# A change to a kernel

A Trainium2 kernel in raw Bass. Each change is traced through the code before it is run; then its result is given, and at the end why.

## The inputs

The reference program's inputs, by name, type and shape:

~~~text
x: float32 [4, 1024, 256]
ctx_1024: float32 [4, 77, 256]
L0_ffn_gate_w: float32 [16, 256]
L0_ffn_gate_b: float32 [16]
L0_ffn_We1: float32 [16, 256, 128]
L0_ffn_be1: float32 [16, 128]
L0_ffn_We2: float32 [16, 128, 256]
L0_ffn_be2: float32 [16, 256]
L0_ffn_We3: float32 [16, 256, 128]
L0_ffn_be3: float32 [16, 128]
L0_ffn_ws1: float32 [256, 256]
L0_ffn_bs1: float32 [256]
L0_ffn_ws2: float32 [256, 256]
L0_ffn_bs2: float32 [256]
L0_ffn_ws3: float32 [256, 256]
L0_ffn_bs3: float32 [256]
~~~

## The kernel

This version passes the check below. Parts that the changes do not touch are left out, as marked.

~~~python
import concourse.bass as bass
from concourse import mybir
ALU = mybir.AluOpType
ACT = mybir.ActivationFunctionType
AX = mybir.AxisListType
F32 = mybir.dt.float32
BF16 = mybir.dt.bfloat16
I32 = mybir.dt.int32
P = 128
QUAD = 32
B, S, D = 4, 1024, 256
CTX = 77
KC = D // P
CH = S // QUAD
W = CH + 1
# ... lines 16 to 21 stand in the diff
G = 4
I = 128
MS = 2
SLOT_TILES = (2 * TOK + E * (P - 1)) // P
SPARE_TILES = 16
RG = TOK + P
ROW = D + 2
WD = D + 2
# ... lines 30 to 40 stand in the diff
    def ps(name, shape, dt=F32):
        return nc.alloc_psum_tensor(name, shape, dt)
    def sem(name):
        return nc.alloc_semaphore(name)
    cost_skew = nc.dram_tensor("cost_skew", (P, NT * W), F32, kind="Internal").ap()
    mask_skew = nc.dram_tensor("mask_skew", (P, NT * CH), BF16, kind="Internal").ap()
# ... lines 47 to 54 left out
    def place(name, shape, dt=F32, at=None):
        cursor = top if at is None else at
        off = cursor[0]
        cursor[0] = off + size(shape, dt)
        assert cursor[0] <= nc.sbuf_usable_end, (name, cursor[0])
        return nc.alloc_sbuf_tensor_at(name, shape, dt, offset=off)
    ident = place("ident", [P, P])
# ... lines 62 to 77 left out
    sw2 = place("sw2", [P, MS, D])
# ... lines 79 to 83 left out
    before = place("before", [P, P], BF16)
    onesb = place("onesb", [P, P], BF16)
# ... lines 86 to 88 left out
    wt = place("wt", [P, 2, TILES])
    etab = place("etab", [P, SLOT_TILES], I32)
    first_row = place("first_row", [P, E])
    fill_row = place("fill_row", [P, E], I32)
# ... lines 93 to 100 stand in the diff
    R = place("R", [P, NT + 1, W])
    m_at = top[0]
    M = place("M", [P, NT, W])
# ... lines 104 to 116 left out
    ctxT = place("ctxT", [P, KC, B, CTX])
    front_end = top[0]
    aa_row = place("aa_row", [P, CTX])
    ctx_parts = place("ctx_parts", [CTX, 3, B, XW], BF16)
# ... lines 121 to 126 stand in the diff
    cursor = [r_at]
    mask = place("mask", [P, NT, CH], BF16, at=cursor)
    maskU = place("maskU", [P, CTX, CH], BF16, at=cursor)
    maskT = place("maskT", [CTX, P, CH], BF16, at=[m_at])
    cursor = [low]
    oh = place("oh", [P, 2, TILES, E], at=cursor)
    orig = place("orig", [P, TILES, E], at=cursor)
    ohb = place("ohb", [P, TILES, E], BF16, at=cursor)
    score, t1, t2, t3 = (place(n, [P, GT, E], at=cursor) for n in ("score", "t1", "t2", "t3"))
    gs, gk, gp = (place(n, [P, GT, G], at=cursor) for n in ("gs", "gk", "gp"))
    r1, r2 = (place(n, [P, GT], at=cursor) for n in ("r1", "r2"))
    slotf = place("slotf", [P, 2, GT], at=cursor)
    te, tend, one_e, jump = (place(n, [P, E], at=cursor) for n in ("te", "tend", "one_e", "jump"))
    assert cursor[0] <= r_at
    jumps = place("jumps", [P, SLOT_TILES, E], at=[low])
    cursor = [r_at]
# ... lines 143 to 149 stand in the diff
    sg = place("sg", [P, 2, P], at=cursor)
    hgT = place("hgT", [P, 2, P], at=cursor)
    rowtab = place("rowtab", [P, SLOT_TILES], I32, at=cursor)
    rowf = place("rowf", [P, SLOT_TILES], at=cursor)
    cursor = [m_at + size([CTX, P, CH], BF16)]
# ... lines 155 to 159 left out
    silu = place("silu", [P, 2, MS, 512], at=cursor)
    assert cursor[0] <= front_end, (cursor[0], front_end)
    b2 = place("b2", [P, E, WD], at=[prev_at])
    cursor = [stage_at]
# ... lines 164 to 168 left out
    psT = [[ps(f"psT{h}{c}", [P, 4, P]) for c in range(KC)] for h in range(2)]
    psD = [ps(f"psD{h}", [P, 4, P]) for h in range(2)]
    psC = [ps(f"psC{i}", [P, 512]) for i in range(2)]
    psA = [psC[c][:, 0:B * CTX] for c in range(KC)]
    psM = psD[1][:, :, :].rearrange("p a b -> p (a b)")[:, 0:B * CTX]
    psS = psC[0][:, 384:384 + CTX]
    psG = psC[0][:, 464:464 + E]
    psW = psD[0][:, 0, 0:KC * E].rearrange("p (c e) -> p c e", c=KC)
    psQ = psC[1][0:CTX, 0:B * E].rearrange("i (b e) -> i b e", b=B)
# ... lines 178 to 187 stand in the diff
    def live(i, c):
        return not isinstance(i, int) or 0 <= 8 * i + c < SLOT_TILES
    def head(i, c):
# ... lines 191 to 207 left out
    const_ready = sem("const_ready")
    pool_step = sem("pool_step")
# ... lines 210 to 222 left out
    turned = sem("turned")
    xT_act = sem("xT_act")
    dist_ready = sem("dist_ready")
# ... lines 226 to 231 stand in the diff
    cost_out = sem("cost_out")
    cost_in = [sem(f"cost_in{part}") for part in range(len(PARTS))]
    mask_ready = sem("mask_ready")
    mask_out = sem("mask_out")
    mask_in = sem("mask_in")
    mask_turned = sem("mask_turned")
# ... lines 238 to 242 left out
    x2_ready = sem("x2_ready")
# ... lines 244 to 260 left out
    ranked = sem("ranked")
    routed = sem("routed")
    weighed = sem("weighed")
# ... lines 264 to 269 stand in the diff
    ctx_gate_read = sem("ctx_gate_read")
    nat_turned = sem("nat_turned")
    nat_copied = sem("nat_copied")
# ... lines 273 to 278 left out
    act_ready = sem("act_ready")
    z_ready = sem("z_ready")
    z_used = sem("z_used")
# ... lines 282 to 300 left out
    bs2_loaded = sem("bs2_loaded")
# ... lines 302 to 306 left out
    with nc.Block() as block:
        @block.sync
        def _(sp):
# ... lines 310 to 318 left out
            for part, (lo, hi) in enumerate(PARTS):
# ... lines 320 to 325 left out
                sp.wait_ge(cost_out, 16 * B * (part + 1))
                if hi == CTX:
                    hi = NT
                sp.dma_start(cst[:, lo:hi, :].rearrange("p t w -> p (t w)"), cost_skew[:, lo * W:hi * W]
                             ).then_inc(cost_in[part], 16)
# ... lines 331 to 340 left out
            sp.dma_start(sw3[:, :, :], ws3.rearrange("(c p) i -> p c i", p=P)).then_inc(shared_small, 16)
            sp.dma_start(sw2[:, :, :], ws2.rearrange("(c p) d -> p c d", p=P)).then_inc(shared_small, 16)
            with nc.allow_non_contiguous_dma(reason="two columns of biases"):
# ... lines 344 to 349 stand in the diff
            sp.wait_ge(turned, 8)
# ... lines 351 to 368 stand in the diff
                sp.reg_load(sp_row[e % 4], fill_row[0:1, e:e + 1])
                at = sp.snap(sp_row[e % 4], min_val=e * RG, max_val=e * RG + TOK)
                sp.dma_start(slot_rows[bass.ds(at, P), :], fill[:, :]).then_inc(filled, 16)
            sp.wait_ge(h_ready, 2 * 4)
            sp.dma_start(b2[:, :, 0:D], be2.partition_broadcast(P)).then_inc(biases_loaded, 16)
            def load_slots(i, u):
                sp.reg_load(sp_row[u], rowtab[0:1, bass.ds(4 * i + u, 1)])
                at = sp.snap(sp_row[u], min_val=0, max_val=E * RG + (SPARE_TILES - 1) * P)
                sp.dma_start(xs[:, u, :], slot_rows[bass.ds(at, P), :]).then_inc(xs_loaded[u], 16)
# ... lines 378 to 384 left out
            sp.wait_ge(scattered, 16 * 2 * TILES)
# ... lines 386 to 392 left out
            for u in range(8):
                sp.wait_ge(res_out[u], 16 * len(range(u, SLOT_TILES, 8)))
# ... lines 395 to 405 left out
        def _(pool):
            pool.memset(zeros[:, :], 0.0).then_inc(zeros_ready, 1)
            pool.memset(ident[:, :], 0.0).then_inc(pool_step, 1)
            pool.memset(ones[:, :], 1.0)
            pool.memset(tiny[:, :], 1e-30).then_inc(fill_ready, 1)
            pool.memset(mean_w[:, :], 1.0 / D).then_inc(const_ready, 1)
# ... lines 412 to 420 stand in the diff
            pool.affine_select(out=low_e[:, :, :], in_=low_e[:, :, :], compare_op=ALU.is_gt, fill=0.0, base=0,
# ... lines 422 to 438 stand in the diff
            pool.iota(fill[:, D:ROW], [[1, 2]], base=DUMP, channel_multiplier=1,
                      allow_small_or_imprecise_dtypes=True).then_inc(fill_ready, 1)
            pool.wait_ge(ctx_loaded, 16)
# ... lines 442 to 444 left out
            pool.tensor_tensor(ctx_rest[:, :, :], ctx_rest[:, :, :], ctx_parts[:, 0, :, 0:D],
                               ALU.subtract).then_inc(split_step, 1)
# ... lines 447 to 449 left out
            pool.tensor_tensor(ctx_rest[:, :, :], ctx_rest[:, :, :], ctx_parts[:, 1, :, 0:D],
                               ALU.subtract).then_inc(split_step, 1)
# ... lines 452 to 454 left out
            pool.wait_ge(ctx_gate_read, 1)
# ... lines 456 to 458 left out
            for part in range(2):
                pool.wait_ge(split_step, 6 + 2 * part)
                pool.tensor_tensor(left, left, ctx_parts[:, part, :, D:XW], ALU.subtract).then_inc(split_step, 1)
                pool.wait_ge(split_step, 7 + 2 * part)
                ins = pool.tensor_copy(ctx_parts[:, part + 1, :, D:XW], left)
# ... lines 464 to 469 stand in the diff
                for w in range(2):
                    pool.indirect_dma_start(
                        out=slot_rows, out_offset=bass.IndirectOffsetOnAxis(ap=slot[:, w, T:T + 1], axis=0),
                        in_=stage[:, T, :], in_offset=None).then_inc(scattered, 16)
            def send(i, u):
                pool.wait_ge(y_read, 8 * i + u + 1)
                pool.sem_inc(passed, 1)
# ... lines 477 to 486 left out
        def _(act):
# ... lines 488 to 496 left out
            def copy_turned(n):
# ... lines 498 to 500 left out
                for c in range(KC):
                    ins = act.activation(xT[:, n % 2, c, :, :], psT[n % 2][c][:, :, :], ACT.Copy)
                ins.then_inc(xT_act, 1)
            def inverse_std(h):
                s = slice(CH // 2 * h, CH // 2 * (h + 1))
                act.wait_ge(var_ready, h + 1)
                act.activation(sm[:, 3, s], sm[:, 2, s], ACT.Ln).then_inc(log_ready, 1)
                act.wait_ge(log_ready, h + 1)
                act.activation(sm[:, 1, s], sm[:, 3, s], ACT.Exp, scale=-0.5).then_inc(std_ready, 1)
            def scaled(n):
                act.wait_ge(dist_ready, n + 1)
                act.wait_ge(norm_ready, n // 4 + 1)
                for k in range(4 * n, 4 * n + 4):
                    ins = act.activation(cost[:, :, 1 + k], psD[n % 2][:, k % 4, 0:CTX], ACT.Identity,
                                         scale=sm[:, 1, k:k + 1], bias=sm[:, 9, k:k + 1])
                ins.then_inc(dist_act, 1)
            copy_turned(0)
            act.wait_ge(gate_turned, 1)
            act.activation(gwT[:, :, :], psW, ACT.Copy).then_inc(gate_ready, 1)
            copy_turned(1)
            act.wait_ge(aa_spread, 1)
            act.activation(aa_row[:, :], psS, ACT.Copy).then_inc(row_ready, 1)
# ... lines 523 to 535 stand in the diff
            act.wait_ge(ctx_gated, 1)
            act.wait_ge(split_step, 5)
            act.activation(ctx_sb[:, :, 0:E], psQ, ACT.Copy, scale=-0.5).then_inc(ctx_gate_read, 1)
            for n in range(8):
# ... lines 540 to 542 left out
                for c in range(KC):
                    ins = act.activation(xT[:, n % 2, c, :, :], psT[n % 2][c][:, :, :], ACT.Copy)
# ... lines 545 to 550 stand in the diff
                    src = psT[q // 2][q % 2][0:CTX, :, :].rearrange("p a b -> p (a b)").bitcast(BF16)
                    src = src.rearrange("i (k p) -> i p k", k=8)
                    ins = act.activation(maskT[:, QUAD * b:QUAD * b + QUAD, 8 * q:8 * q + 8],
                                         src[:, QUAD * b:QUAD * b + QUAD, :], ACT.Copy)
                ins.then_inc(maskT_act, 1)
            act.wait_ge(const_ready, CONSTS)
            act.activation(stage[:, :, D:D + 1], ids[:, :].unsqueeze(2), ACT.Copy).then_inc(ids_staged, 1)
            def turned2(n):
                act.wait_ge(x2_turned, n + 1)
                lo = n % 2 * 2 * P
                act.activation(x2T[:, n // 2, :, lo:lo + 2 * P],
                               psD[0][:, :, :].rearrange("p (c u) t -> p c (u t)", c=KC),
                               ACT.Copy).then_inc(x2T_ready, 1)
            def stage_tile(T):
                act.activation(stage[:, T, 0:D], xk[:, T, 0:D], ACT.Identity, scale=sm[:, 1, T:T + 1],
                               bias=sm[:, 4, T:T + 1]).then_inc(staged, 1)
            def exponentials(g):
                act.wait_ge(shifted, g + 1)
                act.activation(orig[:, GT * g:GT * g + GT, :], t1[:, :, :], ACT.Exp).then_inc(expd, 1)
# ... lines 570 to 624 left out
        def _(pe):
# ... lines 626 to 648 left out
            def warm_up(n):
                for _ in range(n):
                    pe.matmul(psT[1][1][:, :, :].rearrange("p a b -> p (a b)"), onesb[:, :],
                              onesb[:, :].unsqueeze(1).to_broadcast([P, 4, P]), start=True, stop=True)
# ... lines 653 to 691 left out
            mm.then_inc(ctx_gated, 1)
            def turn_nat(n):
                if n >= 2:
                    pe.wait_ge(nat_copied, n - 1)
                for c in range(KC):
                    for k in range(4):
                        mm = pe.transpose(psT[n % 2][c][:, k, :], xk[:, 4 * n + k, c * P:(c + 1) * P], ident[:, :])
                mm.then_inc(nat_turned, 1)
            def gate(n):
                pe.wait_ge(nat_copied, n + 1)
                for k in range(4):
                    for c in range(KC):
                        mm = pe.matmul(psL[:, 4 * n + k, :], xT[:, n % 2, c, k, :], gwT[:, c, :],
                                       start=(c == 0), stop=(c == KC - 1))
                mm.then_inc(x_gated, 1)
# ... lines 707 to 710 left out
            for n in range(8):
                turn_nat(n)
# ... lines 713 to 723 stand in the diff
                    mm = pe.transpose(dst[:, k * P:(k + 1) * P], maskU[:, :, 8 * q + k], identb[:, :])
                mm.then_inc(mask_turned, 1)
            def gather(T):
                if T % GT == 0:
                    pe.wait_ge(maskT_ready, T // GT + 1)
                    pe.wait_ge(maskT_act, T // GT + 1)
                if T >= 2:
                    pe.wait_ge(x2_ready, T - 1)
                b, j = T // 8, T % 8
                lhs = maskT[:, 32 * b + 4 * j:32 * b + 4 * j + 4, :].rearrange("i p k -> i (p k)")
                for part in range(3):
                    mm = pe.matmul(psC[T % 2][:, 0:XW], lhs, ctx_parts[:, part, b, :], start=(part == 0), stop=(part == 2))
                mm.then_inc(gathered, 1)
            def turn2(n):
                pe.wait_ge(staged, 2 * n + 2)
                if n:
                    pe.wait_ge(x2T_ready, n)
                else:
                    pe.wait_ge(x_gate_ready, 1)
                for u in range(2):
                    for c in range(KC):
                        mm = pe.transpose(psD[0][:, 2 * c + u, :], stage[:, 2 * n + u, c * P:(c + 1) * P], ident[:, :])
                mm.then_inc(x2_turned, 1)
            def ranks(g):
                pe.wait_ge(oh_ready, g + 1)
                out_ = psR[:, GT * g:GT * g + GT, :]
                pe.matmul(out_, before[:, :], ohb[:, GT * g:GT * g + GT, :], start=True, stop=False)
                pe.matmul(out_, onesb[:, :], base_e[:, :].unsqueeze(1).to_broadcast([P, GT, E]), start=False, stop=False)
                if g:
                    pe.matmul(out_, onesb[:, :], prevb[:, g, :].unsqueeze(1).to_broadcast([P, GT, E]),
                              start=False, stop=False)
                for t in range(GT - 1):
                    later = GT - 1 - t
                    mm = pe.matmul(psR[:, GT * g + t + 1:GT * g + GT, :], onesb[:, :],
                                   ohb[:, GT * g + t, :].unsqueeze(1).to_broadcast([P, later, E]),
# ... lines 759 to 772 stand in the diff
                                       x2T[:, g, c, :], start=(c == 0), stop=(c == KC - 1))
                mm.then_inc(h_ready, 1)
# ... lines 775 to 807 stand in the diff
                    gather(n + 2)
# ... lines 809 to 826 stand in the diff
            pe.wait_ge(x2T_ready, TILES // 2)
            for g in range(TILES // GT - 1, EARLY):
                shared_h(g, 0)
                shared_z(g - 1)
# ... lines 831 to 833 left out
            def pe_step_of(i, c):
                q = 8 * i + c
                if live(i, c + 1):
# ... lines 837 to 840 left out
                    for k in range(KC):
                        mm = pe.transpose(psX[r % 2][:, k * P:(k + 1) * P], xs[:, r % 4, k * P:(k + 1) * P], ident[:, :])
                    mm.then_inc(x_turned, 1)
# ... lines 844 to 873 left out
        def _(dve):
            done = [0]
            def link(ins):
                done[0] += 1
                ins.then_inc(dve_step, 1)
                dve.wait_ge(dve_step, done[0])
            def start(ins):
                done[0] += 1
                ins.then_inc(dve_step, 1)
            def settle():
                dve.wait_ge(dve_step, done[0])
# ... lines 885 to 897 left out
            def statistics(g):
                dve.wait_ge(x_loaded[g], 16)
                for k in range(8 * g, 8 * g + 8):
                    ins = dve.bn_stats(stats[:, k, :], xc[:, k, :])
                start(ins)
# ... lines 903 to 908 left out
            def norms(h):
# ... lines 910 to 914 left out
                dve.tensor_tensor(sm[:, 9, s], sm[:, 6, s], t, ALU.mult).then_inc(norm_ready, 1)
            def squared(n):
                dve.wait_ge(dist_ready, n + 1)
                dve.wait_ge(norm_ready, n // 4 + 1)
                for k in range(4 * n, 4 * n + 4):
                    ins = dve.tensor_scalar(cost[:, :, 1 + k], psD[n % 2][:, k % 4, 0:CTX], sm[:, 1, k:k + 1],
                                            sm[:, 9, k:k + 1], ALU.mult, ALU.add)
                ins.then_inc(dist_dve, 1)
            dve.wait_ge(const_ready, 2)
            dve.tensor_copy(identb[:, :], ident[:, :]).then_inc(parts_ready, 1)
# ... lines 925 to 933 left out
            for c in range(KC):
                dve.tensor_tensor(ctxT[:, c, :, :].rearrange("p b i -> p (b i)"), psM,
                                  ctxT[:, c, :, :].rearrange("p b i -> p (b i)"), ALU.subtract).then_inc(ctxT_ready, 1)
# ... lines 937 to 945 stand in the diff
            squared(3)
            norms(1)
# ... lines 948 to 950 left out
            dve.wait_ge(dist_act, 4)
            dve.wait_ge(row_ready, 1)
# ... lines 953 to 964 stand in the diff
                dve.scalar_tensor_tensor(out=c, in0=d, scalar=1.5, in1=r, op0=ALU.add,
                                         op1=ALU.mult).then_inc(cost_ready[part], 1)
# ... lines 967 to 973 left out
            dve.tensor_tensor(gwT[:, :, :], gwT[:, :, :], psG.unsqueeze(1).to_broadcast([P, KC, E]),
                              ALU.subtract).then_inc(gate_centred, 1)
            dve.wait_ge(pads_zeroed, 16 * ((NT + 15) // 16))
# ... lines 977 to 982 left out
            for t in range(NT):
                for part, (lo, _) in enumerate(PARTS):
                    if t == lo:
                        dve.wait_ge(cost_in[part], 16)
# ... lines 987 to 1011 left out
            for t in range(NT - 1, -1, -1):
# ... lines 1013 to 1017 left out
                if t:
                    dve.stream_shuffle(A[:, t, CH:W], V[:, t, 0:1], left)
                    start(dve.scalar_tensor_tensor(out=A[:, t, 0:CH], in0=cst[:, t, 0:CH], scalar=0.5,
                                                   in1=V[:, t, 0:CH], op0=ALU.mult, op1=ALU.is_lt))
# ... lines 1022 to 1028 stand in the diff
                for q in (0, 2):
                    src = psT[q // 2][q % 2][0:CTX, :, :].rearrange("p a b -> p (a b)").bitcast(BF16)
                    src = src.rearrange("i (k p) -> i p k", k=8)
                    ins = dve.tensor_copy(maskT[:, QUAD * b:QUAD * b + QUAD, 8 * q:8 * q + 8],
                                          src[:, QUAD * b:QUAD * b + QUAD, :])
                ins.then_inc(maskT_ready, 1)
            def x2_stats(T):
                dve.wait_ge(x2_ready, T + 1)
                return dve.bn_stats(stats[:, T, :], xk[:, T, 0:D])
            def take(*Ts):
                for T in Ts:
                    if T >= TILES:
                        continue
                    dve.wait_ge(gathered, T + 1)
                    dve.tensor_tensor(xk[:, T, :], psC[T % 2][:, 0:XW], xk[:, T, :], ALU.add).then_inc(x2_ready, 1)
                    if T % GT:
                        x2_stats(T - 1)
            def shared_act(g):
                for m in range(MS):
                    dve.wait_ge(silu_ready, 2 * g + m + 1)
                    dve.scalar_tensor_tensor(out=silu[:, g % 2, m, :],
                                             in0=psT[m][1][:, :, :].rearrange("p a b -> p (a b)"),
# ... lines 1051 to 1069 stand in the diff
                return a[:, :, :].rearrange("p t e -> p (t e)")
            def select(g):
                s = slice(GT * g, GT * g + GT)
                po = orig[:, s, :]
                HE = GT * E
# ... lines 1075 to 1080 left out
                hi, lo = (line(a)[:, 0:HE // 2] for a in (t1, t2))
# ... lines 1082 to 1084 left out
                gsf, gkf, gpf = (line(a) for a in (gs, gk, gp))
                dve.tensor_tensor(gsf, hi2[:, :, 0], hi2[:, :, 1], ALU.max)
                dve.tensor_tensor(gkf, hi2[:, :, 0], hi2[:, :, 1], ALU.min)
                link(dve.tensor_tensor(gpf, lo2[:, :, 0], lo2[:, :, 1], ALU.max))
                link(dve.tensor_tensor(gkf, gkf, gpf, ALU.max))
                link(dve.tensor_tensor(gsf, gsf, gkf, ALU.add))
# ... lines 1091 to 1109 stand in the diff
                    link(dve.tensor_tensor(t1[:, :, :], t3[:, :, :], over_e(r1[:, :]), ALU.is_equal))
                    link(dve.tensor_tensor(t1[:, :, :], t1[:, :, :], rev, ALU.mult))
                    link(dve.tensor_reduce(r1[:, :], t1[:, :, :], AX.X, ALU.max))
                    link(dve.tensor_tensor(oh[:, w, s, :], t1[:, :, :], over_e(r1[:, :]), ALU.is_equal))
                    if w == 0:
# ... lines 1115 to 1137 stand in the diff
                dve.wait_ge(ranked, g + 1)
                link(dve.tensor_tensor(prod_s[:, :, :, :], psR[:, s, :].unsqueeze(1).to_broadcast(two), oh[:, :, s, :],
                                       ALU.mult))
                link(dve.tensor_reduce(slotf[:, :, :], prod_s[:, :, :, :], AX.X, ALU.add))
                if g == 0:
                    dve.wait_ge(ids_staged, 1)
                dve.tensor_copy(stage[:, s, D + 1:ROW], slotf[:, 0, :].unsqueeze(2))
                dve.tensor_copy(slot[:, :, s], slotf[:, :, :]).then_inc(routed, 1)
            dve.wait_ge(shared_small, 96)
            dve.wait_ge(const_ready, CONSTS)
# ... lines 1148 to 1150 left out
            for g in range(TILES // GT):
                s = slice(GT * g, GT * g + GT)
                n = GT * (g + 1)
# ... lines 1154 to 1165 stand in the diff
                dve.tensor_tensor(sm[:, 4, s], sm[:, 0, s], sm[:, 1, s], ALU.mult).then_inc(norm2_ready, 1)
# ... lines 1167 to 1204 stand in the diff
            link(dve.tensor_tensor(rowf[:, :], rowf[:, :], tile_row[:, :], ALU.add))
            dve.tensor_copy(rowtab[:, :], rowf[:, :]).then_inc(etab_ready, 1)
            shared_add(TILES // GT - 1)
# ... lines 1208 to 1211 left out
            def dve_step_of(i, c):
# ... lines 1213 to 1221 left out
                if live(i, c + 1):
# ... lines 1223 to 1226 left out
                    dve.tensor_copy(w_now[:, (c + 1) % 2, 0, :], w13f[:, bass.ds(e, 2 * I)]).then_inc(w_dve, 1)
# ... lines 1228 to 1277 left out
~~~

## The check

Each version is built for the chip and then run in the instruction-level simulator with its race detector on. The run must end, and the outputs must be finite and agree with the reference within bounds. A version can fail by a data race, a semaphore race, a deadlock, NaN or inf, wrong values, a read of memory that it has not written, or a refusal by the build. The simulator fills memory that was never written with NaN and refuses most reads of bytes that still belong to an earlier tile.

## Change 1, to the kernel above

~~~diff
--- before.py
+++ after.py
@@ -16,6 +16,8 @@
 CUT = 16
 PARTS = ((0, CUT), (CUT, 40), (40, CTX))
 NT = CTX + QUAD - 1
+MASK_CUTS = (72, 36, 12, 0)
+MASK_HALF = 36
 TILES = B * S // P
 TOK = B * S
 E = 16
@@ -30,11 +32,12 @@
 XW = D + E
 DUMP = 2 * TOK
 BIG = 1e30
+TINY = 1.2e-38
 EPS = 1e-5
 ROUND = 1.5 * 2.0 ** 23
 GT = 8
 EARLY = 6
-CONSTS = 11
+CONSTS = 9
 def build(nc, x, ctx, gate_w, gate_b, we1, be1, we2, be2, we3, be3, ws1, bs1, ws2, bs2, ws3, bs3, out):
     def sb(name, shape, dt=F32):
         return nc.alloc_sbuf_tensor(name, shape, dt)
@@ -93,8 +96,7 @@
     idx = place("idx", [P, 8], I32)
     low_e = place("low_e", [P, G, G])
     rev_e = place("rev_e", [P, E])
-    tile_no = place("tile_no", [P, SLOT_TILES])
-    tile_row = place("tile_row", [P, SLOT_TILES])
+    bs2_rows = place("bs2_rows", [P, D], BF16)
     low = top[0]
     cost = place("cost", [P, CTX, W])
     r_at = top[0]
@@ -121,6 +123,11 @@
     root = place("root", [P, CTX, W], at=[v_at])
     inv = place("inv", [P, CTX, W], at=[f_at])
     rest = place("rest", [P, CTX, W], at=[cst_at])
+    cursor = [low]
+    bs2b = place("bs2b", [P, D], at=cursor)
+    minus = place("minus", [P, P], BF16, at=cursor)
+    bs2_part = place("bs2_part", [P, 2, D], BF16, at=cursor)
+    assert cursor[0] <= r_at
     zeros = place("zeros", [P, W * 16], at=[m_at])
     ctx_sq = place("ctx_sq", [P, KC, B, CTX], at=[m_at + 4096])
     gw = place("gw", [E, D], at=[m_at + 8192])
@@ -143,7 +150,8 @@
     prod_s, prod_w = (place(n, [P, 2, GT, E], at=cursor) for n in ("prod_s", "prod_w"))
     passed_e = place("passed_e", [P, SLOT_TILES, E], at=cursor)
     tmp = place("tmp", [P, 512], at=cursor)
-    bs2b = place("bs2b", [P, D], at=cursor)
+    tile_no = place("tile_no", [P, SLOT_TILES], at=cursor)
+    tile_row = place("tile_row", [P, SLOT_TILES], at=cursor)
     w_now = place("w_now", [P, 2, KC, 2 * I], at=cursor)
     assert cursor[0] <= m_at
     cursor = [m_at]
@@ -178,10 +186,13 @@
     psL = psD[0][:, :, :].rearrange("p a b -> p (a b)").rearrange("p (t e) -> p t e", e=E)
     psR = psD[1][:, :, :].rearrange("p a b -> p (a b)").rearrange("p (t e) -> p t e", e=E)
     psN = psC[0][:, 0:E]
+    psB = psC[1][:, 0:D]
     psX = [psD[h][:, 0:2, :].rearrange("p a b -> p (a b)") for h in range(2)]
     psH = [psT[0][h][:, 0:2, :].rearrange("p a b -> p (a b)") for h in range(2)]
     psY = [psT[1][h][:, 0:2, :].rearrange("p a b -> p (a b)") for h in range(2)]
-    psZ = [psT[1][j][:, :, :].rearrange("p a b -> p (a b)") for j in range(2)]
+    psZ = [[psT[1][j][:, :, :].rearrange("p a b -> p (a b)") for j in range(2)], [psC[j][:, :] for j in range(2)]]
+    def z_bank(g, j):
+        return psZ[0 if g < 2 else 1][j]
     w13f = w13[:, :, :, :].rearrange("p c e i -> p (c e i)")
     w2f = w2[:, :, :].rearrange("p e d -> p (e d)")
     b2f = b2[:, :, :].rearrange("p e d -> p (e d)")
@@ -226,6 +237,7 @@
     dist_act = sem("dist_act")
     dist_dve = sem("dist_dve")
     clipped = sem("clipped")
+    rectified = sem("rectified")
     logged = sem("logged")
     inverted = sem("inverted")
     cost_ready = [sem(f"cost_ready{part}") for part in range(len(PARTS))]
@@ -264,6 +276,12 @@
     totals_ready = sem("totals_ready")
     fill_rows_ready = sem("fill_rows_ready")
     ids_staged = sem("ids_staged")
+    tables_ready = sem("tables_ready")
+    minus_ready = sem("minus_ready")
+    bs2_zeroed = sem("bs2_zeroed")
+    bs2_step = sem("bs2_step")
+    bs2_left = sem("bs2_left")
+    bs2_split = sem("bs2_split")
     gate_mean = sem("gate_mean")
     gate_centred = sem("gate_centred")
     ctx_gated = sem("ctx_gated")
@@ -344,6 +362,7 @@
                 sp.dma_start(sb1[:, :], bs1.rearrange("(m p) -> p m", p=P)).then_inc(shared_small, 16)
                 sp.dma_start(sb3[:, :], bs3.rearrange("(m p) -> p m", p=P)).then_inc(shared_small, 16)
             sp.dma_start(gb[:, :], gate_b.partition_broadcast(P)).then_inc(shared_small, 16)
+            sp.dma_start(bs2b[:, :], bs2.partition_broadcast(P)).then_inc(bs2_loaded, 16)
             sp.wait_ge(fill_ready, 3)
             for n in range(SPARE_TILES):
                 sp.dma_start(slot_rows[E * RG + n * P:E * RG + (n + 1) * P, :], fill[:, :]).then_inc(spare_filled, 16)
@@ -351,18 +370,20 @@
             sp.wait_ge(var_ready, 2)
             for g in range(4):
                 sp.dma_start(xk[:, 8 * g:8 * g + 8, 0:D], xn_dram[:, 8 * g:8 * g + 8, :]).then_inc(x_nat, 16)
-            for part, (lo, hi) in enumerate(((NT // 2, NT), (0, NT // 2))):
+            def read_rows(lo, hi):
+                for b in range(B):
+                    src = bass.AP(tensor=mask_skew.tensor, offset=(b * QUAD * NT + lo) * CH,
+                                  ap=[[(NT + 1) * CH, QUAD], [1, (hi - lo) * CH]])
+                    sp.dma_start(maskU[QUAD * b:QUAD * b + QUAD, lo:hi, :].rearrange("p i w -> p (i w)"),
+                                 src).then_inc(mask_in, 16)
+            for part, lo in enumerate(MASK_CUTS):
+                hi = NT if part == 0 else MASK_CUTS[part - 1]
                 sp.wait_ge(mask_ready, part + 1)
                 sp.dma_start(mask_skew[:, lo * CH:hi * CH], mask[:, lo:hi, :].rearrange("p t w -> p (t w)")
                              ).then_inc(mask_out, 16)
-            sp.wait_ge(mask_out, 32)
-            for b in range(B):
-                src = bass.AP(tensor=mask_skew.tensor, offset=b * QUAD * NT * CH,
-                              ap=[[(NT + 1) * CH, QUAD], [1, CTX * CH]])
-                sp.dma_start(maskU[QUAD * b:QUAD * b + QUAD, :, :].rearrange("p i w -> p (i w)"),
-                             src).then_inc(mask_in, 16)
-            sp.wait_ge(mask_turned, 4)
-            sp.dma_start(bs2b[:, :], bs2.partition_broadcast(P)).then_inc(bs2_loaded, 16)
+                if lo in (MASK_HALF, 0):
+                    sp.wait_ge(mask_out, 16 * (part + 1))
+                    read_rows(*((MASK_HALF, CTX) if lo else (0, MASK_HALF)))
             sp_row = [sp.alloc_register(f"sp_row{u}") for u in range(4)]
             sp.wait_ge(fill_rows_ready, 1)
             for e in range(E):
@@ -412,9 +433,10 @@
             pool.wait_ge(pool_step, 1)
             pool.affine_select(out=ident[:, :], in_=ident[:, :], compare_op=ALU.not_equal, fill=1.0, base=0,
                                pattern=[[-1, P]], channel_multiplier=1).then_inc(const_ready, 1)
+            pool.memset(bs2_rows[:, :], 0.0).then_inc(bs2_zeroed, 1)
             pool.memset(onesb[:, :], 1.0).then_inc(pool_step, 1)
             pool.memset(before[:, :], 1.0).then_inc(pool_step, 1)
-            pool.memset(low_e[:, :, :], 1.0).then_inc(pool_step, 1)
+            pool.memset(low_e[:, :, :], TINY).then_inc(pool_step, 1)
             pool.wait_ge(pool_step, 4)
             pool.affine_select(out=before[:, :], in_=before[:, :], compare_op=ALU.is_gt, fill=0.0, base=0,
                                pattern=[[1, P]], channel_multiplier=-1).then_inc(const_ready, 1)
@@ -422,17 +444,13 @@
                                pattern=[[1, G], [-1, G]], channel_multiplier=0).then_inc(const_ready, 1)
             pool.iota(rev_e[:, :], [[-1, E]], base=E, channel_multiplier=0,
                       allow_small_or_imprecise_dtypes=True).then_inc(const_ready, 1)
-            pool.iota(tile_no[:, :], [[1, SLOT_TILES]], base=0, channel_multiplier=0,
-                      allow_small_or_imprecise_dtypes=True).then_inc(const_ready, 1)
-            pool.iota(tile_row[:, :], [[P, SLOT_TILES]], base=0, channel_multiplier=1,
-                      allow_small_or_imprecise_dtypes=True).then_inc(const_ready, 1)
             pool.iota(first_row[:, :], [[RG, E]], base=0, channel_multiplier=0,
                       allow_small_or_imprecise_dtypes=True).then_inc(const_ready, 1)
             for n, (lo, each) in enumerate(((0, TOK // (P // 2)), (P // 2, P // (P // 2)))):
-                pool.wait_ge(const_ready, 8 + n)
+                pool.wait_ge(const_ready, 6 + n)
                 pool.iota(base_e[lo:lo + P // 2, :], [[each, E]], base=0, channel_multiplier=0,
                           allow_small_or_imprecise_dtypes=True).then_inc(const_ready, 1)
-            pool.wait_ge(const_ready, 10)
+            pool.wait_ge(const_ready, 8)
             pool.iota(ids[:, :], [[2, TILES]], base=0, channel_multiplier=2 * TILES,
                       allow_small_or_imprecise_dtypes=True).then_inc(const_ready, 1)
             pool.memset(fill[:, 0:D], 0.0).then_inc(fill_ready, 1)
@@ -464,6 +482,12 @@
                 if part == 0:
                     ins.then_inc(split_step, 1)
             ins.then_inc(parts_ready, 2)
+            pool.wait_ge(mask_turned, 4)
+            pool.iota(tile_no[:, :], [[1, SLOT_TILES]], base=0, channel_multiplier=0,
+                      allow_small_or_imprecise_dtypes=True).then_inc(tables_ready, 1)
+            pool.wait_ge(tables_ready, 1)
+            pool.iota(tile_row[:, :], [[P, SLOT_TILES]], base=0, channel_multiplier=1,
+                      allow_small_or_imprecise_dtypes=True).then_inc(tables_ready, 1)
             for T in range(TILES):
                 pool.wait_ge(routed, T // GT + 1)
                 pool.wait_ge(staged, T + 1)
@@ -523,13 +547,16 @@
             inverse_std(0)
             for n in range(2, 8):
                 copy_turned(n)
-                if n == 6:
-                    inverse_std(1)
                 if n % 2 == 0:
                     scaled(n - 2)
+                if n == 5:
+                    inverse_std(1)
             scaled(6)
             for part, (lo, hi) in enumerate(PARTS):
                 act.wait_ge(clipped, part + 1)
+                if part:
+                    act.activation(cost[:, lo:hi, 1:W], cost[:, lo:hi, 1:W], ACT.Relu).then_inc(rectified, 1)
+                    act.wait_ge(rectified, part)
                 act.activation(inv[:, lo:hi, 1:W], cost[:, lo:hi, 1:W], ACT.Ln, bias=tiny[:, :]).then_inc(logged, 1)
                 act.wait_ge(logged, part + 1)
                 act.activation(inv[:, lo:hi, 1:W], inv[:, lo:hi, 1:W], ACT.Exp, scale=-0.5).then_inc(inverted, 1)
@@ -545,6 +572,17 @@
                 ins.then_inc(nat_copied, 1)
             act.wait_ge(x_gated, 8)
             act.activation(xk[:, :, D:XW], psL, ACT.Copy).then_inc(x_gate_ready, 1)
+            act.wait_ge(bs2_loaded, 16)
+            act.wait_ge(bs2_zeroed, 1)
+            act.activation(minus[:, :], ident[:, :], ACT.Copy, scale=-1.0).then_inc(minus_ready, 1)
+            act.activation(bs2_rows[0:1, :], bs2b[0:1, :], ACT.Copy)
+            act.activation(bs2_part[:, 0, :], bs2b[:, :], ACT.Copy).then_inc(bs2_step, 1)
+            act.wait_ge(bs2_left, 1)
+            act.activation(bs2_rows[QUAD:QUAD + 1, :], psB[QUAD:QUAD + 1, :], ACT.Copy)
+            act.activation(bs2_part[:, 1, :], psB, ACT.Copy).then_inc(bs2_step, 1)
+            act.wait_ge(bs2_left, 2)
+            act.activation(bs2_rows[2 * QUAD:2 * QUAD + 1, :], psB[2 * QUAD:2 * QUAD + 1, :],
+                           ACT.Copy).then_inc(bs2_split, 1)
             act.wait_ge(mask_turned, 4)
             for b in range(B):
                 for q in (1, 3):
@@ -713,11 +751,21 @@
                 if n:
                     gate(n - 1)
             gate(7)
+            pe.wait_ge(ctx_gate_read, 1)
+            pe.wait_ge(bs2_loaded, 16)
+            pe.wait_ge(minus_ready, 1)
+            pe.wait_ge(bs2_step, 1)
+            pe.matmul(psB, ident[:, :], bs2b[:, :], start=True, stop=False)
+            pe.matmul(psB, minus[:, :], bs2_part[:, 0, :], start=False, stop=True).then_inc(bs2_left, 1)
+            pe.wait_ge(bs2_step, 2)
+            pe.matmul(psB, ident[:, :], bs2b[:, :], start=True, stop=False)
+            pe.matmul(psB, minus[:, :], bs2_part[:, 0, :], start=False, stop=False)
+            pe.matmul(psB, minus[:, :], bs2_part[:, 1, :], start=False, stop=True).then_inc(bs2_left, 1)
             pe.wait_ge(const_ready, CONSTS)
             pe.wait_ge(nat_copied, 8)
-            pe.wait_ge(mask_ready, 2)
+            pe.wait_ge(mask_ready, len(MASK_CUTS))
             warm_up(16)
-            pe.wait_ge(mask_in, 16 * B)
+            pe.wait_ge(mask_in, 2 * 16 * B)
             for q in range(4):
                 dst = psT[q // 2][q % 2][0:CTX, :, :].rearrange("p a b -> p (a b)").bitcast(BF16)
                 for k in range(8):
@@ -759,14 +807,13 @@
                                    start=False, stop=(t == GT - 2))
                 mm.then_inc(ranked, 1)
             def shared_h(g, m):
-                if g:
-                    if m == 0:
-                        pe.wait_ge(act_ready, 2 * g - 1)
-                    else:
-                        pe.wait_ge(z_used, 2 * g)
-                else:
+                if g == 0:
                     pe.wait_ge(maskT_ready, B)
                     pe.wait_ge(maskT_act, B)
+                elif m == 0 or g > 2:
+                    pe.wait_ge(act_ready, 2 * g - 1 + m)
+                else:
+                    pe.wait_ge(z_used, 2 * g)
                 for w, ps_ in ((sw1, psT[m][0]), (sw3, psT[m][1])):
                     for c in range(KC):
                         mm = pe.matmul(ps_[:, :, :].rearrange("p a b -> p (a b)"), w[:, c, m * P:(m + 1) * P],
@@ -775,33 +822,37 @@
             def shared_z(g):
                 pe.wait_ge(act_ready, 2 * g + 2)
                 for j in range(2):
+                    if g == 2:
+                        pe.wait_ge(x2_ready, TILES)
+                        pe.wait_ge(fill_rows_ready, 2)
+                    elif g > 2:
+                        pe.wait_ge(z_used, 2 * (g - 1) + j + 1)
                     for u in range(2):
+                        z = z_bank(g, j)[:, u * D:(u + 1) * D]
+                        pe.matmul(z, onesb[0:3 * QUAD, :], bs2_rows[0:3 * QUAD, :], start=True, stop=False)
                         for m in range(MS):
-                            mm = pe.matmul(psZ[j][:, u * D:(u + 1) * D],
-                                           silu[:, g % 2, m, (2 * j + u) * P:(2 * j + u + 1) * P], sw2[:, m, :],
-                                           start=(m == 0), stop=(m == MS - 1))
+                            mm = pe.matmul(z, silu[:, g % 2, m, (2 * j + u) * P:(2 * j + u + 1) * P], sw2[:, m, :],
+                                           start=False, stop=(m == MS - 1))
                     mm.then_inc(z_ready, 1)
             pe.wait_ge(parts_ready, 3)
             pe.wait_ge(shared_small, 96)
-            for T in range(GT):
+            pe.wait_ge(bs2_split, 1)
+            for T in range(GT + 5):
                 gather(T)
-            for T in range(GT, GT + 4):
+            warm_up(6)
+            for n in range(4):
+                turn2(n)
+            ranks(0)
+            for T in range(GT + 5, 2 * GT):
                 gather(T)
-            turn2(0)
-            turn2(1)
-            gather(GT + 4)
-            gather(GT + 5)
-            turn2(2)
-            turn2(3)
-            gather(GT + 6)
-            ranks(0)
-            gather(GT + 7)
             for g in range(1, TILES // GT):
                 n = GT * (g + 1)
                 more = n < TILES
                 if more:
                     gather(n)
                     gather(n + 1)
+                if g >= 2:
+                    shared_z(g - 2)
                 pe.wait_ge(x2T_ready, 2 * g)
                 shared_h(g - 1, 0)
                 if more:
@@ -809,18 +860,13 @@
                     gather(n + 3)
                 turn2(4 * g)
                 turn2(4 * g + 1)
-                if g >= 2:
-                    shared_z(g - 2)
-                if more:
-                    gather(n + 4)
-                    gather(n + 5)
+                shared_h(g - 1, 1)
                 turn2(4 * g + 2)
                 turn2(4 * g + 3)
                 ranks(g)
                 if more:
-                    gather(n + 6)
-                    gather(n + 7)
-                shared_h(g - 1, 1)
+                    for T in range(n + 4, n + GT):
+                        gather(T)
             pe.wait_ge(totals_ready, 1)
             pe.wait_ge(x2_ready, TILES)
             pe.matmul(psN, onesb[:, :], prevb[:, TILES // GT, :], start=True, stop=True).then_inc(counted, 1)
@@ -937,9 +983,9 @@
             statistics(1)
             settle()
             variance(half(0), var_ready)
-            statistics(2)
             norms(0)
             squared(1)
+            statistics(2)
             statistics(3)
             settle()
             variance(half(1), var_ready)
@@ -953,12 +999,16 @@
             def clip(part):
                 lo, hi = PARTS[part]
                 c = cost[:, lo:hi, 1:W]
-                link(dve.tensor_tensor(c, c, aa_row[:, lo:hi].unsqueeze(2).to_broadcast([P, hi - lo, CH]), ALU.add))
-                dve.tensor_scalar(c, c, 0.0, None, ALU.max).then_inc(clipped, 1)
+                ins = dve.tensor_tensor(c, c, aa_row[:, lo:hi].unsqueeze(2).to_broadcast([P, hi - lo, CH]), ALU.add)
+                if part == 0:
+                    link(ins)
+                    ins = dve.tensor_scalar(c, c, 0.0, None, ALU.max)
+                ins.then_inc(clipped, 1)
             def refine(part):
                 lo, hi = PARTS[part]
                 c, r, d, i = (m[:, lo:hi, 1:W] for m in (cost, root, rest, inv))
-                dve.wait_ge(clipped, part + 1)
+                if part == 0:
+                    dve.wait_ge(clipped, 1)
                 dve.wait_ge(inverted, part + 1)
                 link(dve.tensor_tensor(r, c, i, ALU.mult))
                 link(dve.scalar_tensor_tensor(out=d, in0=r, scalar=-0.5, in1=i, op0=ALU.mult, op1=ALU.mult))
@@ -1022,7 +1072,7 @@
                 ins = path(t)
                 if t:
                     settle()
-                if t in (NT // 2, 0):
+                if t in MASK_CUTS:
                     ins.then_inc(mask_ready, 1)
             dve.wait_ge(mask_turned, 4)
             for b in range(B):
@@ -1051,19 +1101,12 @@
                                              scalar=sb3[:, m:m + 1], in1=silu[:, g % 2, m, :],
                                              op0=ALU.add, op1=ALU.mult).then_inc(act_ready, 1)
             def shared_add(g):
-                if g == 0:
-                    dve.wait_ge(bs2_loaded, 16)
                 for j in range(2):
                     n = 2 * g + j
                     dve.wait_ge(z_ready, n + 1)
-                    if n:
-                        dve.wait_ge(z_used, n)
                     pair = xk[:, 2 * n:2 * n + 2, 0:D]
-                    link(dve.tensor_tensor(tmp[:, :].rearrange("p (t d) -> p t d", t=2),
-                                           psZ[j].rearrange("p (t d) -> p t d", t=2),
-                                           bs2b[:, :].unsqueeze(1).to_broadcast([P, 2, D]), ALU.add))
-                    dve.tensor_tensor(pair, tmp[:, :].rearrange("p (t d) -> p t d", t=2),
-                                      pair, ALU.add).then_inc(z_used, 1)
+                    dve.tensor_tensor(pair, z_bank(g, j).rearrange("p (t d) -> p t d", t=2), pair,
+                                      ALU.add).then_inc(z_used, 1)
             def over_e(ap):
                 return ap.unsqueeze(2).to_broadcast([P, GT, E])
             def line(a):
@@ -1091,19 +1134,15 @@
                 sq = [P, GT, G, G]
                 other = gs[:, :, :].unsqueeze(2).to_broadcast(sq)
                 own = gs[:, :, :].unsqueeze(3).to_broadcast(sq)
-                v4 = [a[:, :, :].rearrange("p t (g h) -> p t g h", g=G) for a in (t1, t2)]
+                v4 = t1[:, :, :].rearrange("p t (g h) -> p t g h", g=G)
                 low4 = low_e[:, :, :].unsqueeze(1).to_broadcast(sq)
-                dve.tensor_tensor(v4[0], other, own, ALU.is_gt)
-                link(dve.tensor_tensor(v4[1], other, own, ALU.is_equal))
-                link(dve.tensor_tensor(v4[1], v4[1], low4, ALU.mult))
-                link(dve.tensor_tensor(v4[0], v4[0], v4[1], ALU.add))
-                link(dve.tensor_reduce(gk[:, :, :], v4[0], AX.X, ALU.add))
-                link(dve.tensor_scalar(gkf, gkf, 1.5, None, ALU.is_lt))
-                dve.tensor_scalar(gpf, gkf, -1.0, BIG, ALU.add, ALU.mult)
+                link(dve.tensor_tensor(v4, own, other, ALU.subtract))
+                link(dve.tensor_tensor(v4, v4, low4, ALU.is_lt))
+                link(dve.tensor_reduce(gk[:, :, :], v4, AX.X, ALU.add))
+                link(dve.tensor_scalar(gpf, gkf, 1.5, -BIG, ALU.is_ge, ALU.mult))
                 sc4, t34 = (a[:, :, :].rearrange("p t (g h) -> p (t g) h", g=G) for a in (score, t3))
                 g4 = [P, GT * G, E // G]
-                link(dve.tensor_tensor(t34, sc4, gkf.unsqueeze(2).to_broadcast(g4), ALU.mult))
-                link(dve.tensor_tensor(t34, t34, gpf.unsqueeze(2).to_broadcast(g4), ALU.add))
+                link(dve.tensor_tensor(t34, sc4, gpf.unsqueeze(2).to_broadcast(g4), ALU.add))
                 rev = rev_e[:, :].unsqueeze(1).to_broadcast([P, GT, E])
                 for w in range(2):
                     link(dve.tensor_reduce(r1[:, :], t3[:, :, :], AX.X, ALU.max))
@@ -1115,23 +1154,21 @@
                         link(dve.scalar_tensor_tensor(out=t3[:, :, :], in0=oh[:, w, s, :], scalar=-4.0 * BIG,
                                                       in1=t3[:, :, :], op0=ALU.mult, op1=ALU.add))
                 dve.tensor_tensor(ohb[:, s, :], oh[:, 0, s, :], oh[:, 1, s, :], ALU.add).then_inc(oh_ready, 1)
-            def weigh(g):
-                s = slice(GT * g, GT * g + GT)
-                two = [P, 2, GT, E]
-                start(dve.tensor_tensor(prod_w[:, :, :, :], orig[:, s, :].unsqueeze(1).to_broadcast(two), oh[:, :, s, :],
-                                        ALU.mult))
-                by_expert = ohb[:, s, :].rearrange("p t e -> p e t")
+            def count(g):
                 dve.wait_ge(oh_ready, g + 1)
-                settle()
-                start(dve.tensor_reduce(t2[:, 0, :], by_expert, AX.X, ALU.add))
-                dve.tensor_reduce(wt[:, :, s], prod_w[:, :, :, :], AX.X, ALU.add)
-                settle()
+                link(dve.tensor_reduce(t2[:, 0, :], ohb[:, GT * g:GT * g + GT, :].rearrange("p t e -> p e t"), AX.X,
+                                       ALU.add))
                 if g == 0:
                     dve.tensor_copy(prevb[:, 1, :], t2[:, 0, :])
                 else:
                     ins = dve.tensor_tensor(prevb[:, g + 1, :], t2[:, 0, :], prevb[:, g, :], ALU.add)
                     if g == TILES // GT - 1:
                         ins.then_inc(totals_ready, 1)
+            def weigh(g):
+                s = slice(GT * g, GT * g + GT)
+                link(dve.tensor_tensor(prod_w[:, :, :, :], orig[:, s, :].unsqueeze(1).to_broadcast([P, 2, GT, E]),
+                                       oh[:, :, s, :], ALU.mult))
+                return dve.tensor_reduce(wt[:, :, s], prod_w[:, :, :, :], AX.X, ALU.add)
             def place_rows(g):
                 s = slice(GT * g, GT * g + GT)
                 two = [P, 2, GT, E]
@@ -1154,12 +1191,7 @@
                 link(x2_stats(n - 1))
                 variance(s, var2_ready)
                 minus_mean(s)
-                if g == 0:
-                    take(n, n + 1, n + 2)
-                else:
-                    take(n, n + 1)
-                    if g >= 2:
-                        shared_act(g - 2)
+                take(n, n + 1)
                 dve.wait_ge(std2_ready, g + 1)
                 inverse_root(s)
                 start(dve.tensor_tensor(t1[:, :, :], xk[:, s, D:XW], over_e(sm[:, 1, s]), ALU.mult))
@@ -1167,38 +1199,38 @@
                 settle()
                 link(dve.tensor_reduce(r1[:, :], t1[:, :, :], AX.X, ALU.max))
                 dve.tensor_tensor(t1[:, :, :], t1[:, :, :], over_e(r1[:, :]), ALU.subtract).then_inc(shifted, 1)
+                take(n + 2)
+                select(g)
+                count(g)
+                if g:
+                    weigh(g - 1)
                 if g == 0:
-                    take(n + 3, n + 4)
-                else:
-                    take(n + 2, n + 3)
-                select(g)
-                weigh(g)
-                if g == 0:
-                    take(n + 5, n + 6)
-                else:
-                    take(n + 4, n + 5)
-                place_rows(g)
+                    take(n + 3)
                 if g >= 2:
                     shared_add(g - 2)
-                if g == 0:
-                    take(n + 7)
-                else:
-                    take(n + 6, n + 7)
-            shared_act(TILES // GT - 2)
+                place_rows(g)
+                if g:
+                    take(n + 3)
+                    shared_act(g - 1)
+                take(*range(n + 4, n + GT))
             dve.wait_ge(counted, 1)
             dve.tensor_tensor(fill_row[:, :], psN, first_row[:, :], ALU.add).then_inc(fill_rows_ready, 1)
-            link(dve.tensor_scalar(te[:, :], psN, (P - 1) / 2.0, 1.0 / P, ALU.add, ALU.mult))
+            start(dve.tensor_scalar(te[:, :], psN, (P - 1) / 2.0, 1.0 / P, ALU.add, ALU.mult))
+            dve.sem_inc(fill_rows_ready, 1)
+            settle()
             link(dve.tensor_scalar(te[:, :], te[:, :], ROUND, None, ALU.add))
             dve.memset(one_e[:, :], 1.0)
             link(dve.tensor_scalar(te[:, :], te[:, :], -ROUND, None, ALU.add))
             dve.tensor_scalar(jump[:, :], te[:, :], -float(P), float(RG), ALU.mult, ALU.add)
             link(dve.tensor_tensor_scan(tend[:, :], one_e[:, :], te[:, :], 0.0, ALU.mult, ALU.add))
+            link(weigh(TILES // GT - 1))
             shared_add(TILES // GT - 2)
             sq = [P, SLOT_TILES, E]
+            dve.wait_ge(tables_ready, 2)
             link(dve.tensor_tensor(passed_e[:, :, :], tend[:, :].unsqueeze(1).to_broadcast(sq),
                                    tile_no[:, :].unsqueeze(2).to_broadcast(sq), ALU.is_le))
+            start(dve.tensor_tensor(jumps[:, :, :], passed_e[:, :, :], jump[:, :].unsqueeze(1).to_broadcast(sq), ALU.mult))
             shared_act(TILES // GT - 1)
-            start(dve.tensor_tensor(jumps[:, :, :], passed_e[:, :, :], jump[:, :].unsqueeze(1).to_broadcast(sq), ALU.mult))
             link(dve.tensor_reduce(tmp[:, 0:SLOT_TILES], passed_e[:, :, :], AX.X, ALU.add))
             dve.tensor_scalar(etab[:, :], tmp[:, 0:SLOT_TILES], float(E - 1), float(WD), ALU.min, ALU.mult)
             link(dve.tensor_reduce(rowf[:, :], jumps[:, :, :], AX.X, ALU.add))
~~~

### Trace

1. Hunks in order.
- Constants: `MASK_CUTS`, `MASK_HALF`, `TINY`, `CONSTS` 11→9.
- SBUF: `bs2_rows` added; `bs2b`, `minus`, `bs2_part` placed at `low` (over `cost`); `tile_no`, `tile_row` placed in the `r_at` region.
- PSUM: `psB` = `psC[1][:, 0:D]`; `z_bank` uses `psC[j]` for g≥2.
- Seven new semaphores.
- SP: the `bs2b` load moves early; the mask round trip is cut into four writes and two reads.
- Pool: `bs2_rows` memset, `low_e` = TINY, two iotas moved late.
- ACT: `inverse_std(1)` moved, Relu added, bs2 split into three bf16 rows.
- PE: split matmuls, new mask counts, `shared_h`/`shared_z` waits, reordered schedule.
- DVE: `statistics(2)` moved, `clip`/`refine`, `shared_add`, `select`, `count`/`weigh`, schedule, sequencer `sem_inc`.

2. `const_ready`. Two iotas leave, so 11−2 = 9. Printed increments: `mean_w`, `ident`, `before`, `low_e` (its line ends on `const_ready`), `rev_e`, `first_row` = 6, matching `6 + n`; two `base_e` make 8; `ids` makes 9. The counts agree.

3. `bs2b` over `cost`. `bs2b` takes bytes low..low+1024; `minus` 256 B and `bs2_part` 1024 B follow. `cost` is 77×33×4 = 10164 B from `low`, so `bs2b` covers rows 0..7 of `cost`. Is the load ordered after the last use of `cost`? It sits after the `PARTS` loop on SP, whose last trip holds `sp.wait_ge(cost_out, 16 * B * (part + 1))` = 192. Those stores follow `cost_ready[part]`, incremented by the final write `out=c` of `refine`, itself behind `inverted` and so behind ACT's reads. That the stores read `cost` lies in lines 320–325, left out. With that wait ahead on the SP queue, the load comes after all three parts are stored. The ACT writes to `minus` and `bs2_part` follow `act.wait_ge(bs2_loaded, 16)`.

4. The same bytes later become `oh` (4096 B at `low`), written by DVE in `select(0)`. DVE has passed `mask_turned` 4, incremented by PE transposes after the split matmuls; the Trainium skill, TensorE page, states matmuls complete in program order. ACT's reads of `bs2b` precede `bs2_step`, which PE awaited. The row-0 copy carries no increment of its own but stands ahead of the one that does in ACT's FIFO. Closed through PE.

5. `psB` in bank `psC[1]`. Earlier reader: `psQ`, closed by `pe.wait_ge(ctx_gate_read, 1)`. First group increments `bs2_left` 1; ACT reads twice, `bs2_step` 2; PE waits 2, rewrites; ACT reads after `bs2_left` 2; `pe.wait_ge(bs2_split, 1)` precedes `gather(1)`. Operands: fp32 `ident` with fp32 `bs2b`, bf16 `minus` with bf16 `bs2_part`; each matmul is of one dtype. ACT starts at partitions 0, 32, 64. The memset is ordered by `bs2_zeroed`. Rows 0, 32, 64 sum to bs2 in three bf16 pieces, K = 96.

6. Mask round trip. NT = 108. Writes: [72,108), [36,72), [12,36), [0,12), matching descending t and four `mask_ready` increments. `read_rows(36, 77)`: partition p reads skew rows p+36..p+76, range 36..107, all written when `mask_out` = 32; only two stores have been issued at that wait, so 32 is unambiguous. `read_rows(0, 36)` reads rows 0..66 after 64. `mask_in` totals 8×16 = 128 = `2 * 16 * B`.

7. New hazard: `maskU` is written while the backward loop still runs t = 35..0. `mask` is 108×64 = 6912 B from `r_at`; `maskU` rows 36..76 cover r_at+9216..r_at+11840, i.e. `R` rows 69..89 (132 B per row). No overlap with `mask`. If the loop reads `R`, rows near t ≤ 35 are far below 69, and `mask` already overwrites `R` bytes during that loop. Forward-pass accesses precede the `mask_ready` 2 increment on DVE through the `settle()` chain. `path(t)` and the aliases of `A`, `V` are left out.

8. `tile_no`/`tile_row` at r_at + 2048 + 5056 + 2048 = r_at+9152, inside `maskU`; `pool.wait_ge(mask_turned, 4)` closes it. The reader has `dve.wait_ge(tables_ready, 2)`. Space: 79×4×2 = 632 B replaces 1024 B.

9. Relu. DVE increments `clipped` on the add for parts 1, 2; ACT waits `clipped` part+1, Relu, `rectified` part, Ln. `refine(part)` waits `inverted` part+1, which follows the Relu. `norms(0)`, `squared(1)` ahead of `statistics(2)` need `std_ready`, from `inverse_std(0)` behind `var_ready` 1, already given. `inverse_std(1)` at n = 5 needs `var_ready` 2, which needs `squared(1)`, `dist_ready` 2, available from `copy_turned(1)`; no cycle.

10. PE/DVE schedule. g = 0: `gather(0..12)`; `gather(12)` needs `x2_ready` 11 = `take(10)`, issued before `select(0)`; `take(11)` needs `gathered` 12, then `place_rows(0)` needs `ranks(0)`, which follows `turn2(0..3)` and `oh_ready` 1. `take(12..15)` meet `gather(13..15)`. g = 1: `gather(16,17)`, `shared_h(0,0)`, `gather(18)` after `take(16)`, `gather(19)` after `take(17)`, `shared_h(0,1)` waits `z_used` nothing (g = 0), `ranks(1)`; DVE `take(19)`, `shared_act(0)`, `take(20..23)`. g = 2: `shared_z(0)` waits `act_ready` 2, given; `shared_h(1,1)` waits `z_used` 2 from `shared_add(0)`, which DVE issues before `place_rows(2)` waits on `ranks(2)`. g = 3: likewise with `z_used` 4 from `shared_add(1)`. No deadlock.

11. Bank `psT[1][0]`: `shared_z(g)` for g<2 waits `act_ready` 2g+2, after silu read it. `shared_h(g,1)` for g>2 waits `act_ready` 2g; `shared_h(2,1)` waits `z_used` 4. Inside a bank, u = 1's `start=True` comes after u = 0's group has finished, so clearing bits harms nothing. `warm_up(6)` writes `psT[1][1]`; `gather(8)` has only waited `maskT_*` 2. DVE reads `psT[0][0]`, `psT[1][0]`; ACT reads q = 3, `psT[1][1]`, for b = 2, 3. Is b = 3 done? `gather(12)` waits on DVE `take(10)`, which follows `inverse_root` behind `std2_ready` 1, an ACT step that stands after the four maskT copies in ACT's program. The increment site is left out; `take(10)` is placed after that wait, so the order runs through it.

12. `psC[0]` at g = 2: `psN` is read by `fill_row` and `te`. `dve.sem_inc(fill_rows_ready, 1)` follows `start(...)` and precedes `settle()`. The Trainium skill, PSUM page, warns that a sequencer increment fires once earlier instructions are dispatched, not complete. So the count can reach 1 from the `sem_inc` before the `fill_row` instruction completes: `sp.wait_ge(fill_rows_ready, 1)` can be met by either increment, then `reg_load` reads `fill_row` unwritten. And `pe.wait_ge(fill_rows_ready, 2)` does not cover the `te` read of `psN`; only `act_ready` 6 does, since `shared_act(2)` precedes it — no, `shared_act(2)` runs before the `te` read, so it does not cover it either.

13. `select`: rank counts `own-other < low`: strict greater where low = 0, ties to lower index where low = TINY (normal fp32). Dropped groups get −BIG. `weigh` is delayed; last `weigh(3)` precedes `jumps`, which overwrites `oh`/`orig` (79×16×4 = 5056 B); `link` orders it.

14. Weighing. The unordered increment of step 12 is present on every schedule. SP has been waiting at value 1 and meets it first, with two increments able to satisfy it; the `psC[0]` data race comes later. Forecast: a semaphore race, with a data race second.

Verdict before the run: it fails with a semaphore race (chance of passing: 25 in 100).

### Result

The version read memory that it had not written, or went out of bounds.

~~~text
RuntimeError: Attempt to read data for sbuf tensor fill_row_78 (id: 35) accessed memory that's uninitialized
~~~

## Trying a fix

Step 12 found this fault. The message names `fill_row` (`fill_row_78`, id 35): `sp.reg_load` read it uninitialized, released by the early `dve.sem_inc(fill_rows_ready, 1)`. The second count has to arrive on completion of the `te` instruction, which also protects `psN` for `pe.wait_ge(fill_rows_ready, 2)`.

~~~diff
--- before.py
+++ after.py
@@ -1216,7 +1216,6 @@
             dve.wait_ge(counted, 1)
             dve.tensor_tensor(fill_row[:, :], psN, first_row[:, :], ALU.add).then_inc(fill_rows_ready, 1)
-            start(dve.tensor_scalar(te[:, :], psN, (P - 1) / 2.0, 1.0 / P, ALU.add, ALU.mult))
-            dve.sem_inc(fill_rows_ready, 1)
-            settle()
+            dve.tensor_scalar(te[:, :], psN, (P - 1) / 2.0, 1.0 / P, ALU.add, ALU.mult).then_inc(fill_rows_ready, 1)
+            dve.wait_ge(fill_rows_ready, 2)
             link(dve.tensor_scalar(te[:, :], te[:, :], ROUND, None, ALU.add))
             dve.memset(one_e[:, :], 1.0)
~~~

Both increments now sit on the two instructions that read `psN`, in DVE order, so 1 means `fill_row` is written and 2 means `te` has read the bank. The DVE wait for 2 replaces `settle()` before `te` is updated; `done` stays matched because `start` is gone too. No space or total changes. The remaining risk is a later fault that the stopped run hid, in the bank reuse of `z_bank` or in left-out lines. Chance of passing: 82 in 100.

The patched version passed the check.

The run confirms that counts attached to the `fill_row` and `te` instructions satisfy the waiters; it was not made on a chip. The patch cures the fault: value 1 comes from the writer, and value 2 follows the `te` read of `psN`. `dve.wait_ge(fill_rows_ready, 2)` replaces `settle()` at the same point, so the patch adds no further DVE wait. One total does change, against what the try says: `dve_step` gets one increment fewer, and `done` falls by one with it. The bank reuse of `z_bank` passed only together with the other hunks; no run tested it alone.

## Why change 1 failed

In the passing kernel the only printed increment rode on the writer, `dve.tensor_tensor(fill_row[:, :], psN, first_row[:, :], ALU.add).then_inc(fill_rows_ready, 1)`, so value 1 meant written. The deciding rule, from the Trainium skill, PSUM page, is that an increment attached to an engine instruction fires on its completion, while one that the sequencer makes alone can fire while that instruction is still in flight. The change added such an increment, `dve.sem_inc(fill_rows_ready, 1)`. By that page a chip is exposed too (not run): a stale row index would send `fill` to wrong `slot_rows`.

The trace in hindsight. Step 12 reached the cause: "can be met by either increment, then `reg_load` reads `fill_row` unwritten". Step 14 dropped that last clause: "with two increments able to satisfy it ... Forecast: a semaphore race, with a data race second". It ranked the ambiguous wait first and the unwritten read not at all. The printed code pointed to that read: the first SP instruction after the wait is `sp.reg_load` of `fill_row`, which has no other printed writer. Why no semaphore race was reported, the message does not say. The second fault of step 12, the `te` read of `psN` that the count of 2 did not cover, is absent from the patched version. The byte counts and semaphore values of steps 2, 3, 6, 7 and 8 recount correctly.

To carry over. When a bare `sem_inc` follows an engine instruction and neither a wait for that instruction's completion nor an explicit drain stands between them, take each wait that the `sem_inc` can help to meet without that instruction's own increment as possibly met before the instruction completes, and read the accesses behind that wait. If one of them reads a buffer whose only writer is the instruction in flight, reckon with a read of unwritten memory as well as with a race.
